# A change to a kernel

A Trainium2 kernel in raw Bass. Each change is traced through the code before it is run; then its result is given, and at the end why.

## The inputs

From the reference program:

~~~python
kernel_name = 'mk_recurrent_d2_jaxref_r4_5af280'
~~~

The reference program's inputs, by name, type and shape:

~~~text
L0_attn_x: float32 [2, 2048, 256]
L0_attn_W_Q: float32 [256, 256]
L0_attn_W_K: float32 [256, 256]
L0_attn_W_V: float32 [256, 256]
L0_attn_W_o: float32 [256, 256]
L0_ffn_centroids: float32 [8, 256]
L0_ffn_ln_g: float32 [8, 256]
L0_ffn_ln_b: float32 [8, 256]
L0_ffn_w1: float32 [8, 1024, 256]
L0_ffn_b1: float32 [8, 1024]
L0_ffn_w2: float32 [8, 256, 1024]
L0_ffn_b2: float32 [8, 256]
L1_attn_Wqkv: float32 [256, 768]
L1_attn_bqkv: float32 [768]
L1_attn_Wproj: float32 [256, 256]
L1_attn_bproj: float32 [256]
L1_ffn_norm_weight: float32 [256]
L1_ffn_gate_weight: bfloat16 [8, 256]
L1_ffn_gate_bias: bfloat16 [8]
L1_ffn_mlp1_weight: bfloat16 [8, 512, 256]
L1_ffn_mlp1_bias: bfloat16 [8, 512]
L1_ffn_mlp2_weight: bfloat16 [8, 256, 256]
L1_ffn_mlp2_bias: bfloat16 [8, 256]
~~~

## The kernel

This version passes the check below. Parts that the changes do not touch are left out, as marked.

~~~python
from contextlib import ExitStack
import numpy as np
import concourse.bass as bass
from concourse import mybir
F32 = mybir.dt.float32
BF16 = mybir.dt.bfloat16
I32 = mybir.dt.int32
U32 = mybir.dt.uint32
ALU = mybir.AluOpType
ACT = mybir.ActivationFunctionType
AX = mybir.AxisListType
P = 128
D = 256
KD = D // P
H = 16
DH = D // H
HG = 4
NG = H // HG
GW = HG * DH
S = 2048
NB = 2
TS = S // P
# ... lines 23 to 30 left out
CH = 512
CT = CH // P
NC = S // CH
NPART = 6
KR = NPART * DH
MR = 2
# ... lines 37 to 56 left out
class Core:
    def __init__(self, nc, stack):
        self.nc, self.stack, self.held = nc, stack, []
    def sb(self, name, shape, dt=F32, stack=None):
        return (stack or self.stack).enter_context(self.nc.sbuf_tensor(name, shape, dt))
    def ps(self, name, cols, dt=F32, stack=None):
        return (stack or self.stack).enter_context(self.nc.psum_tensor(name, [P, cols], dt))
    def sem(self, name):
        return self.stack.enter_context(self.nc.semaphore(name))
# ... lines 66 to 72 left out
    def dram(self, name, shape, dt=F32):
        return self.nc.dram_tensor(name, shape, dt).ap()
# ... lines 75 to 81 left out
    T.cst = core.sb("cst", [P, C_COLS])
    T.idb = core.sb("idb", [P, P], BF16)
    T.mqb = core.sb("mqb", [P, P], BF16)
    T.mkb = core.sb("mkb", [P, P], BF16)
    T.zero = core.sb("zero", [P, D])
    T.idf = T.cst[:, C_ID:C_ID + P]
# ... lines 88 to 102 left out
def row_stats(core, dve, X2, bs, mean, dif, var, stat, merged):
# ... lines 104 to 108 left out
    dve.tensor_tensor(dif[:, :], bs[:, :, 1], bs[:, :, 4], ALU.subtract).then_inc(merged, 1)
# ... lines 110 to 116 left out
def norm_project(core, T, L, x_dram, w_dram, X):
    nc = core.nc
    W3 = 3 * D
    with ExitStack() as st:
        sb = lambda n, s, d=F32: core.sb(f"a{L}_{n}", s, d, st)
        ps = lambda n, c, d=F32: core.ps(f"a{L}_{n}", c, d, st)
        sem = lambda n: core.phase_sem(f"a{L}_{n}")
# ... lines 124 to 155 left out
        if L:
# ... lines 157 to 163 left out
            passed = sem("passed")
# ... lines 165 to 170 left out
        with nc.Block() as block:
            @block.sync
            def _(sp):
                for q in range(4):
                    sp.dma_start(X[:, 8 * q:8 * q + 8, :], xd[:, 8 * q:8 * q + 8, :]).then_inc(x_in[q], 16)
# ... lines 176 to 195 left out
                for b in range(NB):
                    with sp.Fori(0, TS // 2) as i:
                        for u in range(2):
                            n = b * TS + 2 * i + u
                            dst = T.qkv[b * NG:b * NG + NG].rearrange("g p t c -> p g t c")[
                                :, :, bass.ds(2 * i + u, 1), :]
                            src = qs[u][:, :].rearrange("p (g t c) -> p g t c", g=NG, t=1)
                            if L == 0:
                                sp.wait_ge(left_act, n + 3)
                                sp.wait_ge(left_dve, n + 3)
                                sp.dma_start(dst, src).then_inc(out[u], 16)
                            else:
                                sp.wait_ge(biased, n + 3)
                                sp.dma_start(dst[:, :, :, 2 * GW:3 * GW],
                                             src[:, :, :, 2 * GW:3 * GW]).then_inc(out[u], 16)
                                sp.wait_ge(turned_even, n + 1)
                                sp.sem_inc(passed, 1)
                                sp.wait_ge(turned_odd, n + 3)
                                sp.sem_inc(passed, 1)
# ... lines 215 to 218 left out
                sp.dma_start(T.xn_dram.rearrange("(t p) d -> p t d", p=P), X[:, :, :]).then_inc(xn_out, 16)
# ... lines 220 to 349 left out
        sb = lambda n, s, d=F32: core.sb(f"n_{n}", s, d, st)
        sem = lambda n: core.phase_sem(f"n_{n}")
# ... lines 352 to 371 left out
def scores_of_layer1(core, T, X):
    nc = core.nc
    with ExitStack() as st:
        sb = lambda n, s, d=F32: core.sb(f"r_{n}", s, d, st)
        ps = lambda n, c, d=F32: core.ps(f"r_{n}", c, d, st)
        sem = lambda n: core.phase_sem(f"r_{n}")
# ... lines 378 to 399 left out
        scored = sem("scored")
# ... lines 401 to 405 left out
        with nc.Block() as block:
# ... lines 407 to 412 left out
            def _(dve):
# ... lines 414 to 423 left out
                with dve.Fori(0, NT // 2) as i:
# ... lines 425 to 429 left out
                    for u in range(2):
                        n = 2 * i + u
                        dve.wait_ge(scored, n + 3)
# ... lines 433 to 437 left out
            def _(act):
# ... lines 439 to 449 left out
                with act.Fori(0, NT // 2) as i:
                    for u in range(2):
                        n = 2 * i + u
                        act.wait_ge(transposed, n + 1)
                        act.wait_ge(scored, n + 1)
                        act.copy(nT[u][:, :], psT[u][:, 0:D]).then_inc(copied, 1)
            @block.tensor
            def _(pe):
                pe.sem_inc(scored, 2)
                pe.wait_ge(tab_in, 48)
                with pe.Fori(0, NT // 2) as i:
                    for u in range(2):
# ... lines 462 to 464 left out
                        for k in range(KD):
                            t = pe.transpose(psT[u][:, k * P:k * P + P], nf2[:, bass.ds(n * D + k * P, P)],
                                             T.idb[:, :])
                        t.then_inc(transposed, 1)
                    for u in range(2):
# ... lines 470 to 475 left out
                        m.then_inc(scored, 1)
        core.end_phase()
def route(core, T, L):
# ... lines 479 to 482 left out
    with ExitStack() as st:
        sb = lambda n, s, d=F32: core.sb(f"t{L}_{n}", s, d, st)
        ps = lambda n, c, d=F32: core.ps(f"t{L}_{n}", c, d, st)
        sem = lambda n: core.phase_sem(f"t{L}_{n}")
# ... lines 487 to 502 left out
        psR = ps("psR", 512)
        psS = ps("psS", 512)
        step = sem("step")
# ... lines 506 to 514 left out
        with nc.Block() as block:
            @block.vector
            def _(dve):
                done = [0]
                def then(ins):
                    done[0] += 1
                    ins.then_inc(step, 1)
                    dve.wait_ge(step, done[0])
                then(dve.tensor_copy(aff[:, :, :], T.aff[:, :, :]))
                for c in range(NCH):
                    ohc = oh[:, c * NT:(c + 1) * NT, :]
                    then(dve.tensor_reduce(mx[:, c, :], aff[:, :, :], AX.X, ALU.max))
                    then(dve.tensor_tensor(eq[:, :, :], aff[:, :, :], bc(mx[:, c, :], 2, NE), ALU.is_ge))
                    then(dve.tensor_tensor(eq[:, :, :], eq[:, :, :], bc(pick, 1, NT), ALU.mult))
                    then(dve.tensor_reduce(pk[:, :], eq[:, :, :], AX.X, ALU.max))
# ... lines 530 to 535 left out
                then(dve.tensor_copy(tot[:, :, :].rearrange("p t e -> p (t e)"), psS[:, 0:NV * NE]))
                src, sh, k = tot, 1, 0
                while sh < NV:
                    dst = run[k % 2]
                    dve.tensor_copy(dst[:, 0:sh, :], src[:, 0:sh, :])
                    then(dve.tensor_tensor(dst[:, sh:NV, :], src[:, sh:NV, :], src[:, 0:NV - sh, :], ALU.add))
                    src, sh, k = dst, 2 * sh, k + 1
                count = src[:, NV - 1, :]
                then(dve.tensor_tensor(over[:, :, :], bc(count, 2, NV), bc(k128, 1, NE), ALU.is_gt))
                then(dve.tensor_reduce(nt_e[:, :], over[:, :, :], AX.X, ALU.add))
                prev, sh, j = nt_e, 1, 0
                while sh < NE:
                    dst = cum[j % 2]
                    dve.tensor_copy(dst[:, 0:sh], prev[:, 0:sh])
                    then(dve.tensor_tensor(dst[:, sh:NE], prev[:, sh:NE], prev[:, 0:NE - sh], ALU.add))
                    prev, sh, j = dst, 2 * sh, j + 1
                then(dve.tensor_tensor(base[:, :], prev[:, :], nt_e[:, :], ALU.subtract))
                then(dve.tensor_scalar(base[:, :], base[:, :], float(P), None, ALU.mult))
                then(dve.tensor_tensor(past[:, :, :], bc(slot, 2, NE), bc(prev[:, :], 1, NS), ALU.is_ge))
                then(dve.tensor_reduce(eidf[:, :], past[:, :, :], AX.X, ALU.add))
                then(dve.tensor_scalar(eidf[:, :], eidf[:, :], float(NE - 1), None, ALU.min))
                dve.tensor_copy(T.eid[:, 0:NS], eidf[:, :])
                then(dve.tensor_tensor(where[:, :, :], src[:, :, :], tot[:, :, :], ALU.subtract))
# ... lines 559 to 563 left out
                then(dve.tensor_reduce(posf[:, :], where[:, :, :], AX.X, ALU.add))
# ... lines 565 to 567 left out
                else:
                    dve.tensor_tensor(ex[:, 0, :], mx[:, 1, :], mx[:, 0, :], ALU.subtract).then_inc(differ, 1)
# ... lines 570 to 574 left out
            def _(act):
                if L:
                    act.wait_ge(differ, 1)
                    act.activation(ex[:, 1, :], ex[:, 0, :], ACT.Exp).then_inc(expd, 1)
            @block.tensor
            def _(pe):
# ... lines 581 to 583 left out
                pe.matmul(psS[:, 0:NV * NE], T.cst[:, C_ONE:C_ONE + P], flat, start=True, stop=True)\
                    .then_inc(ranked, 1)
            @block.gpsimd
            def _(pool):
                pool.wait_ge(placed, 1)
                pool.wait_ge(T.cleared[L], 16)
                for v in range(NV):
                    rows = T.nf[:, v % NT, :] if L else T.X[:, v, :]
# ... lines 592 to 596 left out
def experts0(core, T):
    nc = core.nc
    with ExitStack() as st:
        sb = lambda n, s, d=F32: core.sb(f"e0_{n}", s, d, st)
        ps = lambda n, c, d=F32: core.ps(f"e0_{n}", c, d, st)
        sem = lambda n: core.phase_sem(f"e0_{n}")
# ... lines 603 to 611 left out
        psT = ps("psT", 512)
        psH = ps("psH", 1024)
        psG = ps("psG", 1024)
        psY = ps("psY", 512)
# ... lines 616 to 632 left out
        with nc.Block() as block:
# ... lines 634 to 679 left out
            def _(act):
# ... lines 681 to 683 left out
                def affine(u, s):
# ... lines 685 to 687 left out
                    for k in range(KD):
                        a = act.activation(xT[u][:, k, :], psT[:, k * P:k * P + P], ACT.Identity,
                                           scale=gbf[:, bass.ds(e * 4 + k, 1)],
# ... lines 691 to 750 left out
def experts1(core, T):
    nc = core.nc
    with ExitStack() as st:
        sb = lambda n, s, d=F32: core.sb(f"e1_{n}", s, d, st)
        ps = lambda n, c, d=F32: core.ps(f"e1_{n}", c, d, st)
        sem = lambda n: core.phase_sem(f"e1_{n}")
# ... lines 757 to 777 left out
        psX = [ps(f"psX{u}", 1024, BF16) for u in range(2)]
        psP = ps("psP", 1024)
        psA = ps("psA", 2048, BF16)
        psY = [ps(f"psY{u}", 512) for u in range(2)]
# ... lines 782 to 791 left out
        step = sem("step")
        split = sem("split")
# ... lines 794 to 801 left out
        pair_of = lambda ap, n: ap[n] if isinstance(n, int) else ap[bass.ds(n, 1)].rearrange("n p s d -> (n p) s d")
        def over_pairs(eng, lo, hi, body):
            with eng.Fori(0, (hi - lo) // 2) as q:
# ... lines 805 to 808 left out
        with nc.Block() as block:
# ... lines 810 to 832 left out
            def _(dve):
                dve.sem_inc(clipped, 1)
                pair = psP[:, :].rearrange("p (s f) -> p s f", s=2)
                def activate(n, u):
                    def then(ins, k):
                        ins.then_inc(step, 1)
                        dve.wait_ge(step, 5 * n + k)
# ... lines 840 to 849 left out
                    then(dve.tensor_tensor(r2[:, :, :], r1[:, :, :], parts[u][:, 0], ALU.subtract), 4)
                    then(dve.tensor_scalar(parts[u][:, 1], r2[:, :, :], 0.0, None, ALU.add), 5)
                    dve.tensor_tensor(parts[u][:, 2], r2[:, :, :], parts[u][:, 1], ALU.subtract)\
                        .then_inc(split, 1)
                over_pairs(dve, 0, NP, activate)
            @block.scalar
            def _(act):
# ... lines 857 to 865 left out
                def sigmoid(n):
                    act.wait_ge(g_ready, n + 1)
                    act.activation(sg[:, :, :], g[:, :, :], ACT.Sigmoid, scale=1.702).then_inc(sig_ready, 1)
# ... lines 869 to 899 left out
            def _(pe):
# ... lines 901 to 906 left out
                expert = lambda s: pe.value_load(T.eid[0:1, s:s + 1] if isinstance(s, int) else
                                                 T.eid[0:1, bass.ds(s, 1)], min_val=0, max_val=NE - 1)
                def turn_x(n, u):
                    pe.wait_ge(x_in[u], uses(n, u) + 16)
                    pe.wait_ge(xT_ready, n + 1)
                    for s in range(2):
                        for k in range(KD):
                            c = (s * KD + k) * P
                            t = pe.transpose(psX[u][:, c:c + P], xs[u][:, s, k * P:k * P + P], T.idb[:, :])
# ... lines 916 to 927 left out
                def turn_a(n, u):
                    pe.wait_ge(split, n + 1)
                    pe.wait_ge(aT_ready, n + 1)
                    for s in range(2):
                        for a in range(NPT):
                            for k in range(KF):
                                c = s * 1024 + a * F1 + k * P
                                t = pe.transpose(psA[:, c:c + P], parts[u][:, a, s, k * P:k * P + P], T.idb[:, :])
                    t.then_inc(a_turned, 1)
                def layer2(n, u):
# ... lines 938 to 940 left out
                    for s, e in enumerate(es):
                        dst = psY[u][:, s * D:s * D + D]
                        for a in range(NPT):
                            for k in range(KF):
                                c = a * F1 + k * P
                                pe.matmul(dst, aT[:, s, c:c + P], w2f[:, bass.ds(e * (KF * D) + k * D, D)],
                                          start=(a == 0 and k == 0), stop=False)
                        m = pe.matmul(dst, row[:, :], b2h[:, bass.ds(e * D, D)], start=False, stop=True)
# ... lines 949 to 965 left out
def gate(core, T, L):
    nc = core.nc
    with ExitStack() as st:
        sb = lambda n, s, d=F32: core.sb(f"g{L}_{n}", s, d, st)
        sem = lambda n: core.phase_sem(f"g{L}_{n}")
        R = 4
# ... lines 972 to 974 left out
        va = [sb(f"va{u}", [P, D]) for u in range(R)]
# ... lines 976 to 986 left out
        step = sem("step")
# ... lines 988 to 992 left out
        with nc.Block() as block:
# ... lines 994 to 1022 left out
            def _(dve):
                done = [0]
                def then(ins):
                    done[0] += 1
                    ins.then_inc(step, 1)
                    dve.wait_ge(step, done[0])
# ... lines 1029 to 1032 left out
                for t in range(NT):
# ... lines 1034 to 1039 left out
                    if L == 0:
                        then(dve.tensor_tensor(va[u][:, :], xn[u][:, :], ya[u][:, :], ALU.add))
                        then(dve.tensor_scalar(vb[u][:, :], xn[u][:, :], be[:, t:t + 1], None, ALU.mult))
                        dve.scalar_tensor_tensor(fo[u][:, :], va[u][:, :], al[:, t:t + 1], vb[u][:, :],
                                                 ALU.mult, ALU.add).then_inc(mixed, 1)
                    else:
                        then(dve.tensor_scalar(va[u][:, :], yb[u][:, :], T.top[:, 1, t:t + 1], None, ALU.mult))
                        dve.tensor_copy(hb[u][:, 1, :], xn[u][:, :])
                        then(dve.scalar_tensor_tensor(hb[u][:, 0, :], ya[u][:, :], T.top[:, 0, t:t + 1],
                                                      va[u][:, :], ALU.mult, ALU.add))
# ... lines 1050 to 1062 left out
def combine(core, T, L, O, x_dram, w_dram, out_dram):
    nc = core.nc
    with ExitStack() as st:
        sb = lambda n, s, d=F32: core.sb(f"c{L}_{n}", s, d, st)
        ps = lambda n, c, d=F32: core.ps(f"c{L}_{n}", c, d, st)
        sem = lambda n: core.phase_sem(f"c{L}_{n}")
# ... lines 1069 to 1077 left out
        psT = [ps(f"psT{u}", 512) for u in range(2)]
        psS = [ps(f"psS{u}", 512) for u in range(2)]
        passed = sem("passed")
        w_in = sem("w_in")
        xg_in = [sem(f"xg_in{u}") for u in range(2)]
        staged = sem("staged")
# ... lines 1084 to 1094 left out
        with nc.Block() as block:
# ... lines 1096 to 1111 left out
            def _(pool):
                for b in range(NB):
                    with pool.Fori(0, TS // 2) as i:
                        for u in range(2):
                            n = b * TS + 2 * i + u
                            pool.wait_ge(turned, n + 1)
                            pool.sem_inc(passed, 1)
                            src = O[:, b * NG:(b + 1) * NG, :, :].rearrange("p g t c -> p g (t c)")[
                                :, :, bass.ds((2 * i + u) * GW, GW)]
                            pool.tensor_copy(os_[u][:, :].rearrange("p (g c) -> p g c", g=NG), src)\
                                .then_inc(staged, 1)
            @block.tensor
            def _(pe):
# ... lines 1125 to 1127 left out
                with pe.Fori(0, NT // 2) as i:
                    for u in range(2):
                        n = 2 * i + u
                        pe.wait_ge(staged, n + 1)
# ... lines 1132 to 1135 left out
                    for u in range(2):
# ... lines 1137 to 1139 left out
                        for k in range(KD):
                            m = pe.matmul(psS[u][:, 0:D], oT[u][:, k * P:k * P + P], w[:, k, :],
# ... lines 1142 to 1144 left out
            def _(dve):
# ... lines 1146 to 1149 left out
                with dve.Fori(0, NT // 2) as i:
                    for u in range(2):
# ... lines 1152 to 1154 left out
                        if L:
                            dve.tensor_tensor(s0[u][:, :], psS[u][:, 0:D], bias[:, :], ALU.add)\
# ... lines 1157 to 1161 left out
                        else:
                            dve.tensor_tensor(s1[u][:, :], psS[u][:, 0:D], g[u][:, :], ALU.mult)\
# ... lines 1164 to 1168 left out
            def _(act):
                act.sem_inc(oT_ready, 2)
                with act.Fori(0, NT // 2) as i:
                    for u in range(2):
                        n = 2 * i + u
                        act.wait_ge(turned, n + 3)
                        act.wait_ge(product, n + 1)
                        act.copy(oT[u][:, :], psT[u][:, 0:D]).then_inc(oT_ready, 1)
                    for u in range(2):
                        n = 2 * i + u
                        act.wait_ge(added, n + 3)
# ... lines 1180 to 1194 stand in the diff
    return CT * c * (c + 1) // 2 + j
def maxima_steps(which, lo, hi):
    out = []
    for n in range(lo, hi):
        out.append(("max", which) + (n,) + PIECES[n])
        if n + 1 == chunk_end(PIECES[n][0]):
            out.append(("negate", which, PIECES[n][0]))
    return out
def attention_plan(kind):
    turns = [("turn", 1, b % 2, b // 2 % HG, b // (2 * HG)) for b in range(4 * HG)]
    if kind == "first":
        out = list(turns)
        for s in maxima_steps(1, 0, AHEAD):
# ... lines 1208 to 1211 left out
    scores = [("score", 0, c, j, h) for c in range(NC) for j in range(CT * (c + 1)) for h in range(HG)]
    tiles = [min(CT, CT * (s[2] + 1) - s[3]) for s in scores]
    at = [sum(tiles[:n]) for n in range(NSCORE + 1)]
    beside = [[] for _ in scores]
    def spread(steps, lo, hi):
        weight = [piece_tiles(*s[3:]) if s[0] == "max" else 0 if s[0] == "negate" else 1 for s in steps]
        total, gone = sum(weight), 0
        for s, w in zip(steps, weight):
            where = lo + (hi - lo) * gone / total
            slot = max(n for n in range(NSCORE) if at[n] <= where)
# ... lines 1222 to 1226 left out
    spread(maxima_steps(0, AHEAD, NPIECE), 0, HG * 70)
    if kind != "tail":
        spread(turns, HG * 3, HG * 64)
        spread(maxima_steps(1, 0, AHEAD), HG * 71, HG * 133)
    plan = []
    for n, s in enumerate(scores):
        _, _, c, j, h = s
        plan.append(s)
        plan += beside[n]
        if h == HG - 1:
            if j:
                plan.append(("value", 0, c, j - 1))
                if j == 2 and (c or kind != "head"):
                    plan.append(("finish", 0, c - 1) if c else ("finish", -1, NC - 1))
            elif c:
                plan += [("value", 0, c - 1, CT * c - 1), ("take", 0, c - 1)]
            elif kind != "head":
                plan += [("value", -1, NC - 1, CT * NC - 1), ("take", -1, NC - 1)]
    if kind == "tail":
        plan += [("value", 0, NC - 1, CT * NC - 1), ("take", 0, NC - 1), ("finish", 0, NC - 1)]
# ... lines 1247 to 1258 left out
def attention(core, T, L, O):
    nc = core.nc
    first, head, body, tail = (Plan(k) for k in ("first", "head", "body", "tail"))
    with ExitStack() as st:
        sb = lambda n, s, d=F32: core.sb(f"s{L}_{n}", s, d, st)
        ps = lambda n, c, d=F32: core.ps(f"s{L}_{n}", c, d, st)
        sem = lambda n: core.phase_sem(f"s{L}_{n}")
        raw = [sb(f"raw{u}", [P, TS, 3 * GW]) for u in range(2)]
        rest = sb("rest", [P, TS, GW])
        qst = sb("qst", [P, TS, HG, NPART, DH], BF16)
        kst = sb("kst", [P, TS, HG, KR + MR], BF16)
# ... lines 1270 to 1284 stand in the diff
        loaded = [sem(f"loaded{u}") for u in range(2)]
        pad_ok = sem("pad_ok")
        passed = sem("passed")
        split = sem("split")
        parts_ready = sem("parts_ready")
        staged = sem("staged")
        stacks_used = sem("stacks_used")
        bank_full = sem("bank_full")
# ... lines 1293 to 1299 stand in the diff
        valued = sem("valued")
        taken = sem("taken")
        rcp_ok = sem("rcp_ok")
        O2 = O[:, :, :, :].rearrange("p n t c -> p (n t c)")
        qd = T.qkv.rearrange("n p t c -> n p (t c)")
        def segments(eng, emit):
            emit(first, -1, 1, 0, None)
            emit(head, 0, 0, first.bank, first)
            base = first.bank + head.bank
            with eng.Fori(0, NU // 2 - 1) as i:
                emit(body, 2 * i + 1, 1, 2 * body.bank * i + base, head)
                emit(body, 2 * i + 2, 0, 2 * body.bank * i + base + body.bank, body)
            emit(tail, NU - 1, 1, base + (NU - 2) * body.bank, body)
        def lifted(plan, before, c, bank0):
            if ("lift", 0, c) in plan.last_use:
                return bank0 + plan.last_use["lift", 0, c] + 2
            return bank0 - (before.bank - before.last_use["lift", 1, c]) + 2
        for c in range(NC):
            key = ("lift", 1, c)
            if key in head.last_use:
# ... lines 1320 to 1325 stand in the diff
                for m in range(2):
                    sp.wait_ge(staged, m + 1)
                    sp.dma_start(raw[m][:, :, :].rearrange("p t c -> p (t c)"), qd[m]).then_inc(loaded[m], 16)
                with sp.Fori(1, NU // 2) as i:
                    for u in range(2):
                        m = 2 * i + u
                        sp.wait_ge(staged, m + 1)
                        sp.dma_start(raw[u][:, :, :].rearrange("p t c -> p (t c)"),
                                     qd[bass.ds(m, 1)].rearrange("n p c -> (n p) c")).then_inc(loaded[u], 16)
            @block.gpsimd
            def _(pool):
                pool.sem_inc(staged, 2)
                for u in range(2):
                    pool.memset(va[u][:, :, :, DH:32], 0.0).then_inc(pad_ok, 1)
                pool.memset(kst[:, :, :, KR:KR + MR], 1.0).then_inc(pad_ok, 1)
                pool.wait_ge(pad_ok, 3)
                for u in range(2):
                    pool.memset(va[u][:, :, :, DH:DH + 1], 1.0).then_inc(pad_ok, 1)
                pool.wait_ge(pad_ok, 5)
                def stage(i):
                    for u in range(2):
                        m = 2 * i + u
# ... lines 1348 to 1378 stand in the diff
                        pool.sem_inc(passed, 1)
                        pool.tensor_copy(va[u][:, :, :, 0:DH],
                                         raw[u][:, :, 2 * GW:3 * GW].rearrange("p t (h d) -> p t h d", h=HG))\
                            .then_inc(staged, 1)
                stage(0)
                with pool.Fori(1, NU // 2) as i:
                    stage(i)
            @block.tensor
# ... lines 1387 to 1392 stand in the diff
                        par = (u + which) % 2
                        m = n + which
                        if kind == "turn":
                            _, _, isk, h, lo = step
                            if (isk, h, lo) == (0, 0, 0):
                                pe.wait_ge(parts_ready, m + 1)
                            pe.wait_ge(bank_free, bank0 + bank + 1)
                            rows = KR + MR if isk else KR
                            for t in range(8):
                                src = kst[:, 8 * lo + t, h, :] if isk else \
                                    qst[:, 8 * lo + t, h, :, :].rearrange("p s d -> p (s d)")
                                x = pe.transpose(psXb[0:rows, t * P:t * P + P], src, T.idb[:, :])
                            x.then_inc(bank_full, 1)
                            if bank == plan.last_use["turn"]:
# ... lines 1407 to 1426 stand in the diff
                            _, _, c, pair = step
                            if pair == 0:
                                pe.wait_ge(max_split, NC * m + c + 1)
                            pe.wait_ge(bank_free, bank0 + bank + 1)
                            for hh in range(2):
                                for i4 in range(CT):
                                    x = pe.transpose(psXb[KR:KR + MR, hh * CH + i4 * P:hh * CH + i4 * P + P],
                                                     nmp[:, i4, 2 * pair + hh, :], T.idb[:, :])
# ... lines 1435 to 1457 stand in the diff
                                    pe.wait_ge(staged, m + 3)
# ... lines 1459 to 1465 stand in the diff
                            _, _, c = step
                            pe.wait_ge(taken, NC * m + c + 2)
                            pe.wait_ge(bank_free, bank0 + bank + 1)
                            for i4 in range(CT):
                                x = pe.transpose(psX[:, i4 * P:i4 * P + P], osb[:, i4 * P:i4 * P + P], T.idf)
                            x.then_inc(bank_full, 1)
                segments(pe, emit)
            @block.scalar
            def _(act):
                act.sem_inc(exped, 2)
                def emit(plan, n, u, bank0, before):
                    for step, bank in plan.steps:
                        kind, which = step[0], step[1]
                        par = (u + which) % 2
                        m = n + which
                        if kind == "turn":
                            _, _, isk, h, lo = step
                            act.wait_ge(bank_full, bank0 + bank + 1)
                            rows = KR + MR if isk else KR
                            dst = kT[par] if isk else qT[par]
                            act.copy(dst[0:rows, h, lo * 1024:lo * 1024 + 1024], psXb[0:rows, 0:1024])\
# ... lines 1487 to 1529 stand in the diff
                            _, _, c, pair = step
                            dve.wait_ge(bank_full, bank0 + bank + 1)
                            dve.tensor_copy(qT[par][KR:KR + MR, 2 * pair:2 * pair + 2, c * CH:c * CH + CH],
                                            psXb[KR:KR + MR, :].rearrange("p (h q) -> p h q", h=2))\
                                .then_inc(bank_free, 1)
                        elif kind == "take":
                            _, _, c = step
                            dve.wait_ge(valued, NGROUP * m + group_number(c, CT * (c + 1)) + 2)
                            dve.tensor_copy(osb[:, :], psV[:, :]).then_inc(taken, 1)
                        elif kind == "finish":
                            _, _, c = step
                            dve.wait_ge(bank_full, bank0 + bank + 1)
                            view = psX[:, :].rearrange("p (t h w) -> p t h w", t=CT, h=HG)
                            dve.reciprocal(rcp[:, :, :], view[:, :, :, DH]).then_inc(rcp_ok, 1)
                            dve.wait_ge(rcp_ok, NC * m + c + 1)
                            dst = O2[:, bass.ds(m * (TS * GW) + c * CT * GW, CT * GW)]
                            dve.tensor_tensor(dst.rearrange("p (t h d) -> p t h d", t=CT, h=HG),
                                              view[:, :, :, 0:DH], bc(rcp[:, :, :], 3, DH), ALU.mult)\
# ... lines 1548 to 1550 left out
def build(nc, ins, out):
    with ExitStack() as stack:
        core = Core(nc, stack)
        class T:
            pass
        T.cst_dram, T.cos_dram, T.sin_dram = ins["cst"], ins["cos"], ins["sin"]
        T.cent_dram, T.w1_dram, T.w2_dram = ins["cent"], ins["w1"], ins["w2"]
        T.gb0_dram, T.b1_dram, T.b2_dram = ins["gb0"], ins["b1"], ins["b2"]
        T.bqkv_dram, T.bproj_dram = ins["bqkv"], ins["bproj"]
        T.nw_dram, T.gw_dram, T.gb_dram = ins["nw"], ins["gw"], ins["gb"]
        T.m1_dram, T.m2_dram, T.mb1_dram, T.mb2_dram = ins["m1"], ins["m2"], ins["mb1"], ins["mb2"]
        T.qkv = core.dram("qkv", [NU, P, TS, 3 * GW])
        T.xn_dram = core.dram("xn", [NT * P, D])
        T.gate_dram = core.dram("gatev", [NT * P, D])
        x1_dram = core.dram("x1", [NT * P, D])
        T.sorted_dram = [core.dram("sorted0", [(SLOT0 + 2) * P, D]), core.dram("sorted1", [(SLOT1 + 2) * P, D], BF16)]
        T.result_dram = [core.dram("result0", [SLOT0 * P, D]), core.dram("result1", [SLOT1 * P, D])]
        load_constants(core, T)
        T.w1_in = core.sem("w1_in")
        T.w2_in = core.sem("w2_in")
        T.cleared = [core.sem("cleared0"), core.sem("cleared1")]
        T.aff = core.sb("aff", [P, NT, NE])
        T.pos = core.sb("pos", [P, 2 * NT], U32)
        T.eid = core.sb("eid", [P, SLOT1 + 2], I32)
        T.top = core.sb("top", [P, 2, NT])
# ... lines 1576 to 1582 left out
        with ExitStack() as st:
            T.w1 = core.sb("w1", [P, NE, KD, F0], F32, st)
            T.w2 = core.sb("w2", [P, NE, F0 // P, D], F32, st)
            with ExitStack() as sx:
                T.X = core.sb("X0", [P, NT, D], F32, sx)
                norm_project(core, T, 0, ins["x"], ins["wqkv0"], T.X)
                norm_again(core, T.X)
# ... lines 1590 to 1592 left out
        with ExitStack() as st:
            O = core.sb("O0", [P, NU, TS, GW], F32, st)
            attention(core, T, 0, O)
            combine(core, T, 0, O, ins["x"], ins["wo0"], x1_dram)
        with ExitStack() as st:
            T.X = core.sb("X1", [P, NT, D], F32, st)
            T.nf = core.sb("nf", [P, NT, D], BF16, st)
            norm_project(core, T, 1, x1_dram, ins["wqkv1"], T.X)
            scores_of_layer1(core, T, T.X)
# ... lines 1602 to 1604 left out
        with ExitStack() as st:
            O = core.sb("O1", [P, NU, TS, GW], F32, st)
            attention(core, T, 1, O)
            combine(core, T, 1, O, x1_dram, ins["wo1"], out)
def kernel(**inputs):
# ... lines 1610 to 1614 left out
    def grouped(q, k, v):
        parts = [_np.reshape(m, m.shape[:-1] + (NG, GW)) for m in (q, k, v)]
# ... lines 1617 to 1647 left out
    feed, ins = {}, {}
    for name, v in arrays.items():
        v = _np.ascontiguousarray(v)
        feed["in_" + name] = v
        ins[name] = nc.dram_tensor("in_" + name, v.shape, _mybir.dt.from_np(v.dtype), kind="ExternalInput").ap()
    out = nc.dram_tensor("out", (NT * P, D), _mybir.dt.from_np(_np.dtype("float32")), kind="ExternalOutput").ap()
    build(nc, ins, out)
    r = _run(nc, [feed], core_ids=[0])
    return r.results[0]["out"].reshape(NB, S, D)
~~~

## The check

Each version is built for the chip and then run in the instruction-level simulator with its race detector on. The run must end, and the outputs must be finite and agree with the reference within bounds. A version can fail by a data race, a semaphore race, a deadlock, NaN or inf, wrong values, a read of memory that it has not written, or a refusal by the build. The simulator fills memory that was never written with NaN and refuses most reads of bytes that still belong to an earlier tile.

## Change 1, to the kernel above

~~~diff
--- before.py
+++ after.py
@@ -1180,15 +1180,14 @@
                         act.dma_start(tile(od, n), r[u][:, :]).then_inc(out[u], 16)
         core.end_phase()
 def unit_maxima():
-    return [(c, i4, h, hf) for c in range(NC) for i4 in range(CT) for h in range(HG)
-            for hf in range(2 if CT * c + i4 >= 8 else 1)]
-def piece_tiles(c, i4, h, hf):
-    return min(8, CT * c + i4 + 1 - 8 * hf)
+    return [(c, i4, h, kc) for c in range(NC) for i4 in range(CT) for h in range(HG) for kc in range(c + 1)]
+def piece_tiles(c, i4, h, kc):
+    return min(CT, CT * (c - kc) + i4 + 1)
 PIECES = unit_maxima()
 NPIECE = len(PIECES)
 NSCORE = sum(CT * (c + 1) * HG for c in range(NC))
 NGROUP = NSCORE // HG
-AHEAD = [n for n in range(NPIECE) if sum(piece_tiles(*p) for p in PIECES[:n]) >= HG * 58][0] // 2 * 2
+AHEAD = [n for n in range(NPIECE) if sum(piece_tiles(*p) for p in PIECES[:n]) >= HG * 58][0]
 def chunk_end(c):
     return sum(p[0] <= c for p in PIECES)
 def group_number(c, j):
@@ -1270,15 +1269,15 @@
         va = [sb(f"va{u}", [P, TS, HG, 32]) for u in range(2)]
         qT = [sb(f"qT{u}", [P, HG, S], BF16) for u in range(2)]
         kT = [sb(f"kT{u}", [P, HG, S], BF16) for u in range(2)]
-        NPB = 8
-        pr = [sb(f"pr{i}", [P, CH]) for i in range(NPB)]
-        half = sb("half", [P, CT, HG, 2])
+        NPB = 4
+        pr = [sb(f"pr{i}", [P, 2, CH]) for i in range(NPB)]
+        piece = sb("piece", [P, CT, HG, NC])
         nm = sb("nm", [P, CT, HG])
         nmp = sb("nmp", [P, CT, HG, MR], BF16)
         osb = sb("osb", [P, CH])
         rcp = sb("rcp", [P, CT, HG])
-        psM = [ps(f"psM{i}", 1024) for i in range(2)]
-        psS = [ps(f"psS{i}", CH) for i in range(2)]
+        psM = [ps(f"psM{i}", CH) for i in range(2)]
+        psS = [ps(f"psS{i}", 2 * CH) for i in range(2)]
         psV = ps("psV", CH)
         psX = ps("psX", 512)
         psXb = psX[:, :].bitcast(BF16)
@@ -1293,7 +1292,7 @@
         bank_free = sem("bank_free")
         rowscores = sem("rowscores")
         reduced = sem("reduced")
-        half_ok = sem("half_ok")
+        row_max = sem("row_max")
         max_split = sem("max_split")
         scored = sem("scored")
         exped = sem("exped")
@@ -1320,6 +1319,33 @@
                 assert head.bank - head.last_use[key] == body.bank - body.last_use[key]
         def first_col(c, j):
             return max(0, j - CT * c) * P
+        def split_unit(eng, u, m, passed=None):
+            q = raw[u][:, :, 0:GW].rearrange("p t (h d) -> p t h d", h=HG)
+            k = raw[u][:, :, GW:2 * GW].rearrange("p t (h d) -> p t h d", h=HG)
+            r = rest[:, :, :].rearrange("p t (h d) -> p t h d", h=HG)
+            Q = lambda s: qst[:, :, :, s, :]
+            K = lambda s: kst[:, :, :, s * DH:(s + 1) * DH]
+            done = [0]
+            def then(ins):
+                done[0] += 1
+                ins.then_inc(split, 1)
+                eng.wait_ge(split, 8 * m + done[0])
+                if passed is not None:
+                    eng.sem_inc(passed, 1)
+            then(eng.tensor_copy(Q(0), q))
+            eng.tensor_copy(Q(1), Q(0))
+            eng.tensor_copy(Q(3), Q(0))
+            then(eng.tensor_tensor(r, q, Q(0), ALU.subtract))
+            then(eng.tensor_copy(Q(2), r))
+            eng.tensor_copy(Q(4), Q(2))
+            then(eng.tensor_tensor(Q(5), r, Q(2), ALU.subtract))
+            then(eng.tensor_copy(K(0), k))
+            eng.tensor_copy(K(2), K(0))
+            eng.tensor_copy(K(5), K(0))
+            then(eng.tensor_tensor(r, k, K(0), ALU.subtract))
+            then(eng.tensor_copy(K(1), r))
+            eng.tensor_copy(K(4), K(1))
+            then(eng.tensor_tensor(K(3), r, K(1), ALU.subtract))
         with nc.Block() as block:
             @block.sync
             def _(sp):
@@ -1348,31 +1374,13 @@
                         pool.wait_ge(loaded[u], 16 * i + 16)
                         pool.wait_ge(stacks_used, m + 1)
                         pool.sem_inc(passed, 1)
-                        q = raw[u][:, :, 0:GW].rearrange("p t (h d) -> p t h d", h=HG)
-                        k = raw[u][:, :, GW:2 * GW].rearrange("p t (h d) -> p t h d", h=HG)
-                        r = rest[:, :, :].rearrange("p t (h d) -> p t h d", h=HG)
-                        Q = lambda s: qst[:, :, :, s, :]
-                        K = lambda s: kst[:, :, :, s * DH:(s + 1) * DH]
-                        done = [0]
-                        def then(ins):
-                            done[0] += 1
-                            ins.then_inc(split, 1)
-                            pool.wait_ge(split, 8 * m + done[0])
-                            pool.sem_inc(passed, 1)
-                        then(pool.tensor_copy(Q(0), q))
-                        pool.tensor_copy(Q(1), Q(0))
-                        pool.tensor_copy(Q(3), Q(0))
-                        then(pool.tensor_tensor(r, q, Q(0), ALU.subtract))
-                        then(pool.tensor_copy(Q(2), r))
-                        pool.tensor_copy(Q(4), Q(2))
-                        then(pool.tensor_tensor(Q(5), r, Q(2), ALU.subtract))
-                        then(pool.tensor_copy(K(0), k))
-                        pool.tensor_copy(K(2), K(0))
-                        pool.tensor_copy(K(5), K(0))
-                        then(pool.tensor_tensor(r, k, K(0), ALU.subtract))
-                        then(pool.tensor_copy(K(1), r))
-                        pool.tensor_copy(K(4), K(1))
-                        then(pool.tensor_tensor(K(3), r, K(1), ALU.subtract))
+                        if isinstance(i, int) and u == 0:
+                            pool.tensor_copy(va[u][:, :, :, 0:DH],
+                                             raw[u][:, :, 2 * GW:3 * GW].rearrange("p t (h d) -> p t h d", h=HG))
+                            pool.wait_ge(parts_ready, 1)
+                            pool.sem_inc(staged, 1)
+                            continue
+                        split_unit(pool, u, m, passed)
                         pool.sem_inc(parts_ready, 1)
                         free = 2 if isinstance(i, int) else NGROUP * (2 * (i - 1) + u + 1) + 2
                         pool.wait_ge(valued, free)
@@ -1387,6 +1395,7 @@
             def _(pe):
                 pe.sem_inc(stacks_used, 1)
                 pe.sem_inc(valued, 2)
+                pe.wait_ge(pad_ok, 5)
                 def emit(plan, n, u, bank0, before):
                     for step, bank in plan.steps:
                         kind, which = step[0], step[1]
@@ -1407,20 +1416,16 @@
                                 pe.wait_ge(bank_full, bank0 + bank + 1)
                                 pe.sem_inc(stacks_used, 1)
                         elif kind == "max":
-                            _, _, k, c, i4, h, hf = step
+                            _, _, k, c, i4, h, kc = step
                             if which and k == 0:
                                 pe.wait_ge(bank_free, bank0 + plan.last_use["turn"] + 2)
                             pe.wait_ge(reduced, NPIECE * m + k + 1)
                             i = CT * c + i4
-                            end = P * (i + 1)
-                            k0, k1 = 1024 * hf, min(1024 * hf + 1024, end)
-                            dst = psM[k % 2]
-                            for a in range(k0, k1, 512):
-                                z = min(a + 512, k1)
-                                x = pe.matmul(dst[:, a - k0:z - k0], qT[par][0:KR, h, i * P:i * P + P],
-                                              kT[par][0:KR, h, a:z], start=True, stop=(z < end))
-                            if k1 == end:
-                                x = pe.matmul(dst[:, end - P - k0:end - k0], T.idb[:, :], T.mqb[:, :],
+                            w = P * piece_tiles(c, i4, h, kc)
+                            x = pe.matmul(psM[k % 2][:, 0:w], qT[par][0:KR, h, i * P:i * P + P],
+                                          kT[par][0:KR, h, kc * CH:kc * CH + w], start=True, stop=(kc < c))
+                            if kc == c:
+                                x = pe.matmul(psM[k % 2][:, w - P:w], T.idb[:, :], T.mqb[:, :],
                                               start=False, stop=True)
                             x.then_inc(rowscores, 1)
                         elif kind == "lift":
@@ -1435,23 +1440,26 @@
                             x.then_inc(bank_full, 1)
                         elif kind == "score":
                             _, _, c, j, h = step
-                            k = HG * group_number(c, j) + h
+                            k = HG // 2 * group_number(c, j) + h // 2
                             if j == 0 and h == 0:
                                 pe.wait_ge(bank_free, lifted(plan, before, c, bank0))
-                            pe.wait_ge(exped, NSCORE * m + k + 1)
+                            if h % 2 == 0:
+                                pe.wait_ge(exped, NSCORE // 2 * m + k + 1)
+                            dst = psS[k % 2][:, h % 2 * CH:h % 2 * CH + CH]
                             a = first_col(c, j)
                             diag = j >= CT * c
-                            x = pe.matmul(psS[k % 2][:, a:CH], kT[par][0:KR + MR, h, j * P:j * P + P],
+                            x = pe.matmul(dst[:, a:CH], kT[par][0:KR + MR, h, j * P:j * P + P],
                                           qT[par][0:KR + MR, h, c * CH + a:c * CH + CH],
                                           start=True, stop=not diag)
                             if diag:
-                                x = pe.matmul(psS[k % 2][:, a:a + P], T.idb[:, :], T.mkb[:, :],
+                                x = pe.matmul(dst[:, a:a + P], T.idb[:, :], T.mkb[:, :],
                                               start=False, stop=True)
-                            x.then_inc(scored, 1)
+                            if h % 2:
+                                x.then_inc(scored, 1)
                         elif kind == "value":
                             _, _, c, j = step
                             g = group_number(c, j)
-                            pe.wait_ge(exped, NSCORE * m + HG * g + HG + 2)
+                            pe.wait_ge(exped, NSCORE // 2 * m + HG // 2 * (g + 1) + 2)
                             if j == 0:
                                 pe.wait_ge(taken, NC * m + c + 1)
                                 if c == 0:
@@ -1459,7 +1467,7 @@
                             a = first_col(c, j)
                             for h in range(HG):
                                 x = pe.matmul(psV[32 * h:32 * h + 32, a:CH], va[par][:, j, h, :],
-                                              pr[(HG * g + h) % NPB][:, a:CH],
+                                              pr[(HG // 2 * g + h // 2) % NPB][:, h % 2, a:CH],
                                               start=(j == 0), stop=(j == CT * c + CT - 1))
                             x.then_inc(valued, 1)
                         elif kind == "finish":
@@ -1487,43 +1495,46 @@
                                 .then_inc(bank_free, 1)
                         elif kind == "score":
                             _, _, c, j, h = step
+                            if h % 2 == 0:
+                                continue
                             g = group_number(c, j)
-                            k = HG * g + h
+                            k = HG // 2 * g + h // 2
                             a = first_col(c, j)
-                            act.wait_ge(scored, NSCORE * m + k + 1)
-                            if h == 0:
+                            act.wait_ge(scored, NSCORE // 2 * m + k + 1)
+                            if h == 1:
                                 act.wait_ge(valued, NGROUP * m + g + 1)
-                            act.activation(pr[k % NPB][:, a:CH], psS[k % 2][:, a:CH], ACT.Exp,
-                                           scale=float(DH) ** -0.5).then_inc(exped, 1)
+                            act.activation(pr[k % NPB][:, :, a:CH],
+                                           psS[k % 2][:, :].rearrange("p (h q) -> p h q", h=2)[:, :, a:CH],
+                                           ACT.Exp, scale=float(DH) ** -0.5).then_inc(exped, 1)
                 segments(act, emit)
             @block.vector
             def _(dve):
                 dve.sem_inc(bank_free, 1)
                 dve.sem_inc(reduced, 2)
                 dve.sem_inc(taken, 1)
+                dve.wait_ge(loaded[0], 16)
+                split_unit(dve, 0, 0)
+                dve.sem_inc(parts_ready, 1)
                 def emit(plan, n, u, bank0, before):
                     for step, bank in plan.steps:
                         kind, which = step[0], step[1]
                         par = (u + which) % 2
                         m = n + which
                         if kind == "max":
-                            _, _, k, c, i4, h, hf = step
+                            _, _, k, c, i4, h, kc = step
                             dve.wait_ge(rowscores, NPIECE * m + k + 1)
-                            w = P * piece_tiles(c, i4, h, hf)
-                            dve.tensor_reduce(half[:, i4, h, hf:hf + 1], psM[k % 2][:, 0:w], AX.X, ALU.max,
+                            w = P * piece_tiles(c, i4, h, kc)
+                            dve.tensor_reduce(piece[:, i4, h, kc:kc + 1], psM[k % 2][:, 0:w], AX.X, ALU.max,
                                               negate=True).then_inc(reduced, 1)
                         elif kind == "negate":
                             _, _, c = step
                             g = NC * m + c
                             dve.wait_ge(reduced, NPIECE * m + chunk_end(c) + 2)
-                            if c >= 2:
-                                dve.tensor_tensor(nm[:, :, :], half[:, :, :, 0], half[:, :, :, 1], ALU.min)\
-                                    .then_inc(half_ok, 1)
-                            else:
-                                dve.tensor_copy(nm[:, :, :], half[:, :, :, 0]).then_inc(half_ok, 1)
-                            dve.wait_ge(half_ok, 2 * g + 1)
-                            dve.tensor_copy(nmp[:, :, :, 0], nm[:, :, :]).then_inc(half_ok, 1)
-                            dve.wait_ge(half_ok, 2 * g + 2)
+                            dve.tensor_reduce(nm[:, :, :], piece[:, :, :, 0:c + 1], AX.X, ALU.min)\
+                                .then_inc(row_max, 1)
+                            dve.wait_ge(row_max, 2 * g + 1)
+                            dve.tensor_copy(nmp[:, :, :, 0], nm[:, :, :]).then_inc(row_max, 1)
+                            dve.wait_ge(row_max, 2 * g + 2)
                             dve.tensor_tensor(nmp[:, :, :, 1], nm[:, :, :], nmp[:, :, :, 0], ALU.subtract)\
                                 .then_inc(max_split, 1)
                         elif kind == "lift":
~~~

### Trace

1. Hunks in order.
   - `unit_maxima`/`piece_tiles`: max pieces now span 512 columns, indexed by `kc`. `AHEAD` is no longer rounded to even.
   - Buffers: `pr` is 4 of [P,2,CH], `piece` replaces `half`, `psM` is 2×512, `psS` is 2×1024. `row_max` replaces `half_ok`.
   - `split_unit` is factored out of the pool code.
   - Pool: for unit 0 it only copies `va[0]`, waits `parts_ready`, does `sem_inc(staged, 1)` and continues.
   - PE: a new `wait_ge(pad_ok, 5)`, one matmul per piece, score pairs, new `exped` counts and new `pr` indices.
   - ACT: one Exp per pair of heads.
   - DVE: splits unit 0 before its plan. The negate step is a reduce with min over `piece`.

2. Are the piece counts consistent? Chunk c has 16(c+1) pieces, so NPIECE = 16+32+48+64 = 160. First piece: c=0, i4=0, kc=0 gives 1 tile, w=128, and the mask goes on 0:128. Middle: c=2, i4=1, kc=0 gives min(4,10)=4, w=512, `stop` true, no mask. Last: c=3, i4=3, kc=3 gives 4 tiles, with the mask at 384:512. The step tuple is ("max", which, n, c, i4, h, kc), so `s[3:]` has four items, as `piece_tiles` expects.

3. Does an odd `AHEAD` break the `psM` alternation? Buffers go by k % 2, and k is contiguous across plans: AHEAD..159 for one unit, then 0.. of the next. NPIECE is even, so the alternation holds over the unit boundary. PE waits `reduced >= 160m+k+1` with a start value of 2. Piece 2 therefore waits for 3, which is the reduce of piece 0, the last user of its bank. The parity of `AHEAD` does not enter.

4. Negate: could it read `piece` too early or unwritten? It waits `reduced >= 160m + chunk_end(c) + 2`, which is every reduce up to the chunk's end. It reads 0:c+1, and the chunk writes every kc in 0..c. Each entry is a negated maximum, so min gives the negated row maximum. `row_max` rises by 2 per chunk, matching `2*g+1` and `2*g+2`. The next chunk's write to `piece` comes after the wait on `2*g+1`.

5. PSUM space: psM takes 2 banks, psS 4, psV 1 and psX 1, which is 8. SBUF: `pr` is 16 KiB per partition before and after. `piece` is 256 bytes against 128 for `half`, so growth is tiny.

6. Score pairs: NSCORE = 160, so 80 pairs per unit. PE at even h waits `exped >= 80m+k+1`, start value 2. For k=0 and k=1 this passes; k=2 needs 3, which is Exp 0 finished, the reader of `psS[0]`. The odd head writes the second half of the same pair, already free. Each half is one bank, so each matmul stays inside a bank. `scored` rises on the odd matmul, and PE matmuls complete in order, so it covers the even one. ACT reads columns a:CH of both halves, all written by both heads. The Trainium skill says trn2 can read several PSUM banks with one instruction.

7. `pr` reuse: group g uses slots 2g and 2g+1 mod 4, so its predecessor is group g-2. ACT waits `valued >= 40m+g+1` at h == 1, start value 2. For g=2 that is 3, which is group 0 consumed. The value step waits `exped >= 80m+2(g+1)+2`, both Exps of group g. At unit boundaries 80 % 4 = 0. Last group g=39 waits 80m+82, which the last Exp of the unit reaches.

8. DVE split of unit 0: `loaded[0] >= 16` comes from SP, released by `staged` = 2 at the pool's start, so there is no cycle. There are eight `then` calls, so `split` reaches 8. Pool starts unit 1 with 9, after it has waited `parts_ready >= 1`, which DVE raises only after waiting `split >= 8`. Increments of `split` by two engines are thus ordered. Pool's reuse of `rest` is ordered by the same wait. Copies such as K(4) carry no increment, but a later incremented operation on the same FIFO engine follows them.

9. Pads: `kst` columns KR:KR+MR are set by pool, and unit 0's `parts_ready` now comes from DVE. That would leave PE's transposes unordered with the memset, but `pe.wait_ge(pad_ok, 5)` covers all five memsets. DVE writes only columns below KR, so no bytes are shared.

10. Who signals that `va[0]` is written and `raw[0]` read? The old line was `pool.tensor_copy(va[u]...)` with `.then_inc(staged, 1)`. For unit 0 the new code is a bare `pool.tensor_copy(...)`, then `pool.wait_ge(parts_ready, 1)`, `pool.sem_inc(staged, 1)`, `continue`. Does anything prove that the copy has finished? `parts_ready` is raised by DVE, which never waits for this copy. `sem_inc` is a standalone increment. The Trainium skill's PSUM page says that semaphore operations run on the sequencer, which waits for earlier instructions to be dispatched, not completed; completion is marked by an increment attached to the engine instruction, or by one on a drain.

11. Who acts on that value? `staged` goes 2 → 3 by this increment. SP at m=2 waits `staged >= 3` and then DMAs into `raw[0]`, which the copy reads in columns 2*GW:3*GW. PE's first value step of m=0 waits `staged >= 3` and then reads `va[0]`, which the copy writes. Unit 1's attached increment makes it 4, but neither consumer waits for 4. Is there another path? Pool's `pad_ok` increments precede the copy. `stacks_used` and `valued` come from PE. So nothing orders the copy's completion before the DMA write or the matmul read. In time the DVE split probably outlasts the copy, so values would likely be right, but a detector going by ordering sees a race. The printed code elsewhere is careful here: PE waits `bank_full` for its own transpose before `pe.sem_inc(stacks_used, 1)`.

12. Remaining: the unit 1 path in `stage(0)` waits `stacks_used >= 2`, which PE raises after unit 0's turns, fed by DVE's `parts_ready`; no cycle. Skipping the `valued` wait for unit 0 is harmless, since `va[0]` has no reader yet.

13. Weighing: the piece and pair arithmetic holds, space holds, and no deadlock appears. The one fault is the detached `staged` increment after the untracked copy, leaving `raw[0]` and `va[0]` unordered against the reload DMA and the value matmuls. The forecast is a data race report, with some doubt about whether the detector counts a standalone increment as following earlier work of the same engine.

Verdict before the run: it fails with a data race (chance of passing: 36 in 100).

### Result

The version failed with a data race.

~~~text
RaceCondition: Single-core race (core 0)
WRITE(s0_raw0) without proper synchronization with prior op READ(s0_raw0) which is Pool instruction #75, but this WRITE is only synchronized with Pool instructions through #74. The current op is SDMA packets on HWDGE queue of SP (qSPDynamicHW) engines 0,1,2,3,4,5,6,7,8,9,10,11,12,13,14,15 (#207 on engine 0).
Prior Instruction I-2193 :  PL TensorCopy out=[dt.float32@s0_va0_set:[[2048, 128], [32, 64], [1, 16]]] in=[dt.float32@s0_raw0_set+128:[[3072, 128], [192, 16], [1, 64]]] 
Current Instruction I-2169 :  SP DMACopy out=[dt.float32@s0_raw0_set:[[3072, 128], [1, 3072]], R64[SP_bcreg0_lo:SP_bcreg0_hi]] in=[dt.float32@qkv_set:R[SP_tmp_2167][[3072, 128], [1, 3072]], R64[SP_bcreg0_lo:SP_bcreg0_hi]] queue=qSPDynamicHW mode=Copy oob_is_err=True cce_op=AluOpType.bypass single_packet=False ant_dge_precooked=True  update:S[s0_loaded0]+=16
~~~

## Trying a fix

Steps 10 and 11 found this: Pool #75 is the bare va0 copy reading raw0, and the SP reload is ordered only through #74. The repair attaches `staged` to the copy and keeps `parts_ready` ahead of it, since DVE's split also reads `raw[0]`.

~~~diff
--- before.py
+++ after.py
@@ -1376,8 +1376,9 @@
                         pool.sem_inc(passed, 1)
                         if isinstance(i, int) and u == 0:
+                            pool.wait_ge(parts_ready, 1)
+                            pool.sem_inc(passed, 1)
                             pool.tensor_copy(va[u][:, :, :, 0:DH],
-                                             raw[u][:, :, 2 * GW:3 * GW].rearrange("p t (h d) -> p t h d", h=HG))
-                            pool.wait_ge(parts_ready, 1)
-                            pool.sem_inc(staged, 1)
+                                             raw[u][:, :, 2 * GW:3 * GW].rearrange("p t (h d) -> p t h d", h=HG))\
+                                .then_inc(staged, 1)
                             continue
                         split_unit(pool, u, m, passed)
~~~

`staged` reaches 3 only when the copy completes, and the copy starts after DVE's split of unit 0, so both readers of `raw[0]` precede the reload and `va[0]` is written before the value matmuls. The count stays the same, and DVE needs nothing from this copy, so no cycle arises. `passed` gains one increment, with no printed waiter. A later fault in the new plan or pairing could still have been hidden, but none is visible. Chance of passing: 86 in 100.

The patched version passed the check.

The run confirms that the attached `staged` and the earlier `parts_ready` wait leave no race, and that no hidden fault showed in the new plan or pairing. It does not test whether the added `passed` increment is needed, and the patched version was not run on a chip. The patch cures the fault. It gives up the overlap of the `va[0]` copy with DVE's split of unit 0; an increment of the copy's own, waited for later, would have kept it.

## Why change 1 failed

The deciding rule is in the Trainium skill's PSUM page: a detached semaphore operation follows only the dispatch of earlier instructions, so completion is marked by an increment attached to the engine instruction, or by one on a drain, and here the copy has neither before `staged` rises. In the passing kernel the copy carried `.then_inc(staged, 1)`, after Pool's own waited split. By that rule a chip can be harmed as well; how often is not run, and the DVE split gives the copy time but no guarantee.

The trace in hindsight. The forecast was right. Step 10 decided it by asking what proves the bare copy complete, and step 11 followed the value 3 to the reload at m=2. Recounted, 160 pieces, 80 pairs, eight `then` calls, `split` at 9 for unit 1 and `pad_ok` at 5 all hold.

Steps 11 and 13 go too far on `va[0]`. By the printed `spread`, the head's first turn stands beside score 3, before the first value step, and waits for `parts_ready` at 2. Pool raises that only after its unit 1 split, which is queued behind the copy. PE's read is thus probably ordered after the copy; this is inferred, since lines 1222 to 1226 are left out.

The result settles the doubt of step 13: the checker does not take a detached increment as proof of the earlier Pool copy. It names only the `raw[0]` half of step 11. That the split "probably outlasts the copy" is not run. The patched version passed, which bears out the counts of steps 2 to 8 as far as the check reaches.

To carry over. When a change replaces an engine instruction's own `then_inc` with a separate `sem_inc`, check that the engine first executes an explicit drain or waits on an increment that comes after the instruction's completion: its own, that of a later engine instruction in the same engine's in-order queue, or that of a drain. A wait on another engine's work proves it only where that work itself waited for the instruction's completion.
